# A change to a kernel

A Trainium2 kernel in raw Bass. Each change is traced through the code before it is run; then its result is given, and at the end why.

## The inputs

From the reference program:

~~~python
kernel_name = 'mk_adj_resnorm_d4_adj_r2_c87d3d'
~~~

The reference program's inputs, by name, type and shape:

~~~text
x: float32 [128, 64, 384]
adj: float32 [128, 64, 64]
L0_gnn_Wq: float32 [384, 384]
L0_gnn_Wk: float32 [384, 384]
L0_gnn_Wv: float32 [384, 384]
L0_gnn_bv: float32 [384]
L0_gnn_Wo: float32 [384, 384]
L0_gnn_bo: float32 [384]
L1_gnn_Wq: float32 [384, 384]
L1_gnn_bq: float32 [384]
L1_gnn_Wk: float32 [384, 384]
L1_gnn_bk: float32 [384]
L1_gnn_Wv: float32 [384, 384]
L1_gnn_bv: float32 [384]
L1_gnn_beta: float32 []
L2_gnn_Wl: float32 [2, 384, 384]
L2_gnn_bl: float32 [2, 384]
L2_gnn_Ws: float32 [2, 384, 384]
L2_gnn_bs: float32 [2, 384]
L2_gnn_Wr: float32 [2, 384, 384]
L2_gnn_br: float32 [2, 384]
L2_gnn_ln_w: float32 [2, 384]
L2_gnn_ln_b: float32 [2, 384]
L3_gnn_Wq: float32 [384, 384]
L3_gnn_Wk: float32 [384, 384]
L3_gnn_Wv: float32 [384, 384]
L3_gnn_bv: float32 [384]
L3_gnn_Wo: float32 [384, 384]
L3_gnn_bo: float32 [384]
~~~

## The kernel

This version passes the check below. Parts that the changes do not touch are left out, as marked.

~~~python
from contextlib import ExitStack
import concourse.bass as bass
from concourse import mybir
F32 = mybir.dt.float32
F32R = mybir.dt.float32r
ALU = mybir.AluOpType
ACT = mybir.ActivationFunctionType
AX = mybir.AxisListType
P = 128
NODES = 64
D = 384
KT = D // P
HEADS = 12
PAIRS = HEADS // 2
GPU = P // NODES
UNITS = 4
ROWS = P * UNITS
LN_EPS = 1e-5
LN_EPS_INNER = 1e-12
MASKED = -9000000000000000.0
SPLIT = ((0, 0), (1, 0), (0, 1))
def counted(value):
# ... lines 23 to 29 stand in the diff
    with eng.Fori(1, pairs - 1) as pair:
        for par in range(2):
            group(pair * 2 + par, pair, par)
    for par in range(2):
        group(groups - 2 + par, pairs - 1, par)
class Shared:
    def __init__(self, nc, ctx, first_mats):
        def sb(name, shape, dt=F32):
            return ctx.enter_context(nc.sbuf_tensor(name, shape, dt))
        self.ones = sb("ones", [P, P])
        self.ident = sb("ident", [P, P])
        self.pick = sb("pick", [P, P], F32R)
        self.mhalf = sb("mhalf", [P, 1])
        self.epst = sb("epst", [P, 1])
        self.epsi = sb("epsi", [P, 1])
        self.v2 = [sb(f"v2{b}", [P, UNITS * GPU, PAIRS, 64]) for b in range(2)]
        self.k4 = [sb(f"k4{b}", [P, GPU, KT, 4, NODES]) for b in range(2)]
        self.raw = [sb(f"raw{m}", [P, KT, D]) for m in range(4)]
        self.s_raw = [nc.alloc_semaphore(f"s_raw{m}") for m in range(4)]
        self.loads = [0] * 4
        c_const = nc.alloc_semaphore("c_const")
        c_zero = nc.alloc_semaphore("c_zero")
        c_pick = nc.alloc_semaphore("c_pick")
        with nc.Block() as block:
# ... lines 54 to 57 left out
            def _(pool):
                nc.gpsimd.memset(self.ones[:, :], 1.0).then_inc(c_const, 1)
                nc.gpsimd.memset(self.mhalf[:, :], -0.5).then_inc(c_const, 1)
                nc.gpsimd.memset(self.epst[:, :], LN_EPS).then_inc(c_const, 1)
                nc.gpsimd.memset(self.epsi[:, :], LN_EPS_INNER).then_inc(c_const, 1)
                pool.wait_ge(c_const, 4)
                nc.gpsimd.affine_select(out=self.ident[:, :], in_=self.ones[:, :], compare_op=ALU.is_equal, fill=0.0,
                                        base=0, pattern=[[-1, P]], channel_multiplier=1).then_inc(c_const, 1)
                for b in range(2):
                    nc.gpsimd.memset(self.k4[b][:, :, :, :, :], 0.0).then_inc(c_zero, 1)
            @block.vector
            def _(dve):
                nc.vector.memset(self.pick[:, :].bitcast(F32), 0.0).then_inc(c_pick, 1)
                dve.wait_ge(c_pick, 1)
                dve.wait_ge(c_const, 4)
                for row in (0, 32):
                    nc.vector.tensor_copy(self.pick[row:row + 1, :], self.ones[row:row + 1, :]).then_inc(c_const, 1)
                for b in range(2):
                    nc.vector.memset(self.v2[b][:, :, :, :], 0.0).then_inc(c_zero, 1)
    def load(self, sp, mats, free=None):
        for m, mat in enumerate(mats):
            if free:
                free(m)
            sp.dma_start(self.raw[m][:, :, :], mat.rearrange("(t p) n -> p t n", p=P)).then_inc(self.s_raw[m], 16)
            self.loads[m] += 1
class Pass:
    def __init__(self, nc, ctx, tag):
        self.nc, self.ctx, self.tag, self.sems = nc, ctx, tag, []
    def sb(self, name, shape, dt=F32):
        return self.ctx.enter_context(self.nc.sbuf_tensor(f"{self.tag}_{name}", shape, dt))
    def ps(self, name, shape):
        return self.ctx.enter_context(self.nc.psum_tensor(f"{self.tag}_{name}", shape, F32))
    def sem(self, name):
        self.sems.append(self.nc.alloc_semaphore(f"{self.tag}_{name}"))
        return self.sems[-1]
def attention_pass(nc, tag, src, dst, adj, weights, scale, transposed, wo, bv, bo, beta, edge_factor, groups,
                   shared, next_mats):
    units = groups * UNITS
    mats, row_bias_cols = weights
    NM = len(mats)
    src_g = src.rearrange("(i u p) d -> i p u d", u=UNITS, p=P)
    adj_g = adj.rearrange("(i u p) k -> i p u k", u=UNITS, p=P)
    src_u = src.rearrange("(i u p) d -> i u p d", u=UNITS, p=P)
    dst_u = dst.rearrange("(i u p) d -> i u p d", u=UNITS, p=P)
# ... lines 102 to 113 stand in the diff
        xT = [a.sb(f"xT{b}", [P, 2, KT, ROWS], F32R) for b in range(2)]
        edge = [a.sb(f"edge{b}", [P, UNITS, NODES]) for b in range(2)]
        off = a.sb("off", [P, UNITS, NODES])
        sbias = [a.sb(f"sbias{b}", [P, UNITS, NODES]) for b in range(2)]
        qT = [a.sb(f"qT{b}", [P, KT, ROWS]) for b in range(2)]
        kT = [a.sb(f"kT{b}", [P, KT, ROWS]) for b in range(2)]
        v2, k4 = shared.v2, shared.k4
# ... lines 121 to 123 left out
        pT = [a.sb(f"pT{b}", [P, PAIRS, P]) for b in range(2)]
        oT = [a.sb(f"oT{b}", [P, 2, KT, P], F32R if wo else F32) for b in range(2)]
        xr = [a.sb(f"xr{b}", [P, D]) for b in range(2)]
        res = [a.sb(f"res{b}", [P, D]) for b in range(2)]
        ln = [a.sb(f"ln{b}", [P, 10]) for b in range(2)]
        yo = [a.sb(f"yo{b}", [P, D]) for b in range(2)]
        ps_s = a.ps("ps_s", [P, 2 * 512])
        ps_t = a.ps("ps_t", [P, 2 * 512])
        ps_o = a.ps("ps_o", [P, 512])
        ps_y = a.ps("ps_y", [P, 512])
# ... lines 134 to 140 stand in the diff
        s_xr = [a.sem(f"s_xr{b}") for b in range(2)]
        s_out = [a.sem(f"s_out{b}") for b in range(2)]
        pe_x, pe_p, pe_s, pe_t, pe_o, pe_y = (a.sem(x) for x in ("pe_x", "pe_p", "pe_s", "pe_t", "pe_o", "pe_y"))
        act_x, act_qk, act_v, act_e, act_pT, act_o = (
            a.sem(x) for x in ("act_x", "act_qk", "act_v", "act_e", "act_pT", "act_o"))
        dve_x, dve_off, dve_bias, dve_k4, dve_sc, dve_mx, dve_mn, dve_sum, dve_inv, dve_o = (
            a.sem(x) for x in ("dve_x", "dve_off", "dve_bias", "dve_k4", "dve_sc", "dve_mx", "dve_mn",
# ... lines 148 to 157 stand in the diff
        def exists(i, pos):
            return inside(i + (2 if AHEAD[pos][0] == "x" else 1), groups)
        def bank_of(par, pos):
            return ps_p[(par + pos) % 2]
        def user_before(i, pos):
            while True:
                pos -= 2
                if pos < 0:
                    i, pos = i - 1, pos + len(AHEAD)
                if exists(i, pos) or isinstance(i, int) and i < -1:
                    return i, AHEAD[pos]
        block = ctx.enter_context(nc.Block())
# ... lines 170 to 179 stand in the diff
            if beta is not None:
                sp.dma_start(betas[:, :], beta.to_broadcast([P, 1])).then_inc(s_small, 16)
            sp.dma_start(edge[0][:, :, :], adj_g[0]).then_inc(s_edge[0], 16)
# ... lines 183 to 189 stand in the diff
            def group(i, pair, par):
                for s in range(UNITS):
                    n = i * UNITS + s
                    if s == 0 and inside(i + 1, groups):
                        if counted((i - 1) * UNITS + UNITS):
                            sp.wait_ge(dve_sc, (i - 1) * UNITS + UNITS)
                        sp.dma_start(edge[1 - par][:, :, :], adj_g[i + 1]).then_inc(s_edge[1 - par], 16)
                    if s == 0 and inside(i + 2, groups):
                        sp.wait_ge(pe_x, KT * (i + 2))
                        sp.dma_start(xa[:, :, :], src_g[i + 2]).then_inc(s_xa, 16)
                    if counted(n - 1):
# ... lines 201 to 212 stand in the diff
        def _(pool):
            def rstd(n, b):
                if inside(n, units):
                    pool.wait_ge(dve_mv, n + 1)
# ... lines 217 to 222 stand in the diff
                    rstd(n - 2, b)
                    pool.wait_ge(dve_mx, n + 1)
                    if counted(2 * (n - 1)):
                        pool.wait_ge(pe_t, 2 * (n - 1))
# ... lines 227 to 237 stand in the diff
        def _(pe):
            if transposed:
                for m in range(NM):
                    pe.wait_ge(s_raw[m], loaded[m])
                    for t in range(KT):
# ... lines 243 to 245 left out
                        for o in range(KT):
                            last = nc.tensor.transpose(ps_w[step % 4][:, o * P:(o + 1) * P],
                                                       raw[m][:, o, t * P:(t + 1) * P], ident[:, :])
                        last.then_inc(pe_w, 1)
            def rows_T(g, t, bank):
                for u in range(UNITS):
                    last = nc.tensor.transpose(bank[:, u * P:(u + 1) * P], xa[:, u, t * P:(t + 1) * P], ident[:, :])
                last.then_inc(pe_x, 1)
            def ahead(i, par, pos):
                if not exists(i, pos):
                    return
                bank = bank_of(par, pos)
# ... lines 258 to 261 left out
                elif kind == "v":
                    if counted(UNITS * (at + 1) + o + 1):
                        pe.wait_ge(act_v, UNITS * (at + 1) + o + 1)
# ... lines 265 to 268 left out
                if kind == "x":
                    pe.wait_ge(s_xa, 16 * (i + 3))
                    rows_T(i + 2, o, bank)
                    return
                pe.wait_ge(act_x, KT * (i + 2))
# ... lines 274 to 286 stand in the diff
                        for t in range(KT):
                            last = nc.tensor.matmul(bank[:, :], W[m][:, l, t, o * P:(o + 1) * P], rows[:, r, t, :],
                                                    start=c + t == 0, stop=c == 2 and t == KT - 1)
                last.then_inc(pe_p, 1)
            def scores(n, par, s):
                if not inside(n, units):
# ... lines 293 to 296 left out
                for t in range(KT):
                    for g in range(GPU):
                        c = s * P + g * NODES
                        last = nc.tensor.matmul(ps_s[g * NODES:(g + 1) * NODES, t * 256:(t + 1) * 256],
                                                qT[par][:, t, c:c + NODES], k4[s % 2][:, g, t, :, :],
                                                start=True, stop=True)
                last.then_inc(pe_s, 1)
            def probs_T(n, b):
                if not inside(n, units):
                    return
                pe.wait_ge(pool_p, n + 1)
                for h in range(PAIRS):
                    if h in (0, 4):
                        if counted(2 * n - 1 + (h == 4)):
                            pe.wait_ge(act_pT, 2 * n - 1 + (h == 4))
                    last = nc.tensor.transpose(ps_t[:, h * P:(h + 1) * P], pr[b][:, 2 * h:2 * h + 2, :], ident[:, :])
                    if h in (3, 5):
                        last.then_inc(pe_t, 1)
            def values(n, par, s):
# ... lines 316 to 322 stand in the diff
                    if counted(n):
                        pe.wait_ge(dve_o, n)
                for h in range(PAIRS):
                    for g in range(GPU):
                        r = 64 * (h % 2)
                        last = nc.tensor.matmul(ps_o[r:r + 64, (h // 2) * P + g * NODES:(h // 2) * P + (g + 1) * NODES],
                                                v2[par][:, GPU * s + g, h, :], pT[s % 2][:, h, g * NODES:(g + 1) * NODES],
                                                start=True, stop=True)
                last.then_inc(pe_o, 1)
            def output(n, b):
                if not inside(n, units):
                    return
                pe.wait_ge(act_o, n + 1)
                if counted(n):
                    pe.wait_ge(dve_res, n)
                if wo:
# ... lines 339 to 346 stand in the diff
                last.then_inc(pe_y, 1)
            pe.wait_ge(s_xa, 16)
            pe.wait_ge(dve_w, steps)
            for t in range(KT):
                if t == 2:
# ... lines 352 to 358 left out
            def group(i, pair, par):
# ... lines 360 to 369 left out
            over_groups(pe, groups, group)
# ... lines 371 to 374 left out
        def _(act):
            for step in range(steps):
                m, t = divmod(step, KT)
                if transposed:
                    act.wait_ge(pe_w, step + 1)
                    nc.scalar.activation(W[m][:, 0, t, :], ps_w[step % 4][:, :D], ACT.Copy).then_inc(act_w, 1)
# ... lines 381 to 392 stand in the diff
            def taken(g, gpar, idx, bank):
# ... lines 394 to 402 stand in the diff
                            act.wait_ge(dve_k4, UNITS * (g - 1))
                    out = (qT, kT)[m][gpar][:, o, :]
                    if row_bias_cols:
                        i = nc.scalar.activation(out, bank[:, :], ACT.Identity, bias=qkb[:, m, o:o + 1])
                    else:
                        i = nc.scalar.activation(out, bank[:, :], ACT.Copy)
                    i.then_inc(act_qk, 1)
                else:
# ... lines 411 to 413 left out
                    for g2 in range(GPU):
                        for odd in range(2):
                            got = bank[g2 * NODES:(g2 + 1) * NODES, :D].rearrange("p (h o d) -> p h o d", o=2, d=32)
                            i = nc.scalar.activation(v2[gpar][64 * odd:64 * odd + 64, GPU * u + g2, :, 32 * odd:32 * odd + 32],
                                                     got[:, :, odd, :], ACT.Copy)
                    i.then_inc(act_v, 1)
# ... lines 420 to 433 left out
            def probs_T(n, b):
                if not inside(n, units):
                    return
                for half, (lo, hi) in enumerate(((0, 4), (4, 6))):
                    act.wait_ge(pe_t, 2 * n + half + 1)
                    if counted(n - 1):
                        act.wait_ge(pe_o, n - 1)
                    nc.scalar.activation(pT[b][:, lo:hi, :], ps_t[:, lo * P:hi * P].rearrange("p (h q) -> p h q", q=P),
                                         ACT.Copy).then_inc(act_pT, 1)
            def exp(n, b):
                act.wait_ge(pool_sub, n + 1)
                nc.scalar.activation(pr[b][:, :, :], pr[b][:, :, :], ACT.Exp).then_inc(act_e, 1)
            def values(n, b):
                if not inside(n, units):
# ... lines 448 to 454 left out
                nc.scalar.activation(oT[b][:, 0, :, :], ps_o[:, :D].rearrange("p (t q) -> p t q", q=P),
                                     ACT.Copy).then_inc(act_o, 1)
            def group(i, pair, par):
# ... lines 458 to 465 left out
                    if not BETWEEN[s][0]:
                        exp(n, s % 2)
                    fill(i, par, s, 2)
            over_groups(act, groups, group)
            probs_T(units - 1, 1)
# ... lines 471 to 489 stand in the diff
                                        ALU.subtract).then_inc(dve_x, 1)
            def fill(i, par, s):
                for chunk in BETWEEN[s]:
                    for pos in chunk:
                        kind, t = AHEAD[pos]
                        if kind == "x" and exists(i, pos):
                            rows_T(i + 2, par, t, bank_of(par, pos))
            def edges(g, pair, gpar):
                if not inside(g, groups):
                    return
                dve.wait_ge(s_edge[gpar], 16 * (pair + 1))
                if beta is not None:
# ... lines 502 to 504 left out
                    nc.vector.scalar_tensor_tensor(out=sbias[gpar][:, :, :], in0=edge[gpar][:, :, :], scalar=betas[:, 0:1],
                                                   in1=off[:, :, :], op0=ALU.mult, op1=ALU.add).then_inc(dve_bias, 1)
                else:
                    nc.vector.tensor_scalar(sbias[gpar][:, :, :], edge[gpar][:, :, :], edge_factor, 0.0, ALU.mult, ALU.add).then_inc(dve_bias, 1)
            def spread(n, i, par, s):
                if not inside(n, units):
# ... lines 511 to 514 left out
                for j in range(4):
                    q = slice(32 * j, 32 * j + 32)
                    got = kT[par][q, :, s * P:(s + 1) * P].rearrange("p t (g k) -> p g t k", g=GPU)
                    last = nc.vector.tensor_copy(k4[s % 2][q, :, :, j, :], got)
                last.then_inc(dve_k4, 1)
            def softmax_max(n, par, s):
# ... lines 521 to 523 left out
                if counted(n - 1):
                    dve.wait_ge(pool_sub, n - 1)
                nc.vector.scalar_tensor_tensor(
                    out=sc[b][:, :, :], in0=ps_s[:, :HEADS * NODES].rearrange("p (h k) -> p h k", k=NODES), scalar=scale,
                    in1=sbias[par][:, s, :].unsqueeze(1).to_broadcast([P, HEADS, NODES]), op0=ALU.mult, op1=ALU.add,
                ).then_inc(dve_sc, 1)
                dve.wait_ge(dve_sc, n + 1)
                if counted(n - 1):
                    dve.wait_ge(pool_p, n - 1)
# ... lines 533 to 535 left out
            def softmax_sum(n, s):
                b = s % 2
                dve.wait_ge(act_e, n + 1)
                nc.vector.tensor_reduce(st[b][:, 2, :], pr[b][:, :, :], AX.X, ALU.add).then_inc(dve_sum, 1)
# ... lines 540 to 553 left out
            def low_part(n, b):
                if not inside(n, units) or not wo:
                    return
                dve.wait_ge(act_o, n + 1)
                nc.vector.tensor_tensor(oT[b][:, 1, :, :], ps_o[:, :D].rearrange("p (t q) -> p t q", q=P),
                                        oT[b][:, 0, :, :].bitcast(F32), ALU.subtract).then_inc(dve_o, 1)
            def residual(n, count, b):
# ... lines 561 to 571 stand in the diff
                if not inside(n, units):
                    return
                dve.wait_ge(pool_rs, n + 1)
                dve.wait_ge(dve_mv, n + 1)
                if counted(16 * count):
                    dve.wait_ge(s_out[b], 16 * count)
                nc.vector.tensor_scalar(yo[b][:, :], res[b][:, :], ln[b][:, 6:7], ln[b][:, 9:10], ALU.subtract,
                                        ALU.mult).then_inc(dve_y, 1)
            if row_bias_cols or beta is not None:
                dve.wait_ge(s_small, 16 * n_small)
# ... lines 582 to 590 left out
            def group(i, pair, par):
                ni[0] = i
                for s in range(UNITS):
                    n = i * UNITS + s
                    count = pair * 4 + 2 * par + s // 2 - 1
                    residual(n - 2, count, s % 2)
                    softmax_max(n, par, s)
                    normed(n - 2, count, s % 2)
# ... lines 599 to 602 left out
                    if s == 2:
                        edges(i + 1, pair + (1 if par else 0), 1 - par)
# ... lines 605 to 607 left out
            over_groups(dve, groups, group)
# ... lines 609 to 614 left out
def digcn_pass(nc, tag, src, dst, adj, mats, row_biases, ln_scale, ln_shift, residual_src, groups, shared,
               next_mats):
    units = groups * UNITS
# ... lines 618 to 621 left out
    ends = residual_src is not None
    if ends:
        res_u = residual_src.rearrange("(i u p) d -> i u p d", u=UNITS, p=P)
    with ExitStack() as ctx:
        a = Pass(nc, ctx, tag)
        W = [a.sb(f"w{m}", [P, 2, KT, D], F32R) for m in range(3)]
        ident, ones, pick, raw, s_raw = shared.ident, shared.ones, shared.pick, shared.raw, shared.s_raw
        mhalf, epst, epsi = shared.mhalf, shared.epst, shared.epsi
        loaded = [16 * n for n in shared.loads]
        brow = a.sb("brow", [P, 3, D])
        bround = a.sb("bround", [P, 3, D], F32R)
        bias = a.sb("bias", [P, 3, D], F32R)
        gain = a.sb("gain", [P, D])
        shift = a.sb("shift", [P, D])
        after = a.sb("after", [P, P])
        before = a.sb("before", [P, P])
        same = a.sb("same", [P, NODES])
# ... lines 639 to 641 left out
        half = a.sb("half", [P, UNITS, NODES])
# ... lines 643 to 660 left out
        xr = [a.sb(f"xr{b}", [P, D]) for b in range(2)]
# ... lines 662 to 669 left out
        s_edge = [a.sem(f"s_edge{b}") for b in range(2)]
        s_xr = [a.sem(f"s_xr{b}") for b in range(2)]
        s_out = [a.sem(f"s_out{b}") for b in range(2)]
        s_small, s_xa, c_zero, c_row, c_mask = (a.sem(x) for x in ("s_small", "s_xa", "c_zero", "c_row", "c_mask"))
        pe_w, act_w, dve_w = a.sem("pe_w"), a.sem("act_w"), a.sem("dve_w")
        pe_x, pe_h, pe_u, pe_a, pe_c = (a.sem(x) for x in ("pe_x", "pe_h", "pe_u", "pe_a", "pe_c"))
        act_x, act_h, act_half, act_e, act_a, act_y = (
            a.sem(x) for x in ("act_x", "act_h", "act_half", "act_e", "act_a", "act_y"))
        dve_x, dve_h, dve_u, dve_mx, dve_sum, dve_inv, dve_dsum, dve_deps, dve_rs, dve_attn, dve_wide, dve_dg, dve_part = (
            a.sem(x) for x in ("dve_x", "dve_h", "dve_u", "dve_mx", "dve_sum", "dve_inv", "dve_dsum", "dve_deps",
                               "dve_rs", "dve_attn", "dve_wide", "dve_dg", "dve_part"))
        dve_c, dve_bn, dve_mv, dve_g, dve_o, dve_r, dve_bn2, dve_mv2, dve_y = (
            a.sem(x) for x in ("dve_c", "dve_bn", "dve_mv", "dve_g", "dve_o", "dve_r", "dve_bn2", "dve_mv2", "dve_y"))
        pool_sub, pool_p, pool_d, pool_pick, pool_a, pool_ve, pool_rs, pool_ve2, pool_rs2 = (
            a.sem(x) for x in ("pool_sub", "pool_p", "pool_d", "pool_pick", "pool_a", "pool_ve", "pool_rs", "pool_ve2", "pool_rs2"))
        n_small = 3 * 2 + 2
        steps = 3 * KT
        zeros = 2
        masks = 3
        rows_ready = 3 * 2
# ... lines 690 to 692 left out
        def _(sp):
            sp.dma_start(xa[:, :, :], src_g[0]).then_inc(s_xa, 16)
            sp.dma_start(edge[0][:, :, :], adj_g[0]).then_inc(s_edge[0], 16)
            for j, b in enumerate(row_biases):
                for row in (0, 32):
                    sp.dma_start(brow[row:row + 1, j, :], b).then_inc(s_small, 16)
            sp.dma_start(gain[:, :], ln_scale.to_broadcast([P, D])).then_inc(s_small, 16)
            sp.dma_start(shift[:, :], ln_shift.to_broadcast([P, D])).then_inc(s_small, 16)
            sp.wait_ge(pe_x, KT)
            sp.dma_start(xa[:, :, :], src_g[1]).then_inc(s_xa, 16)
            shared.load(sp, next_mats, lambda m: sp.wait_ge(dve_w, KT * min(m + 1, 3)))
            def store(n, i, s):
                if inside(n, units):
                    sp.wait_ge(dve_y if ends else act_y, n + 1)
                    sp.dma_start(dst_u[i, s], yo[s % 2][:, :]).then_inc(s_out[s % 2], 16)
            def group(i, pair, par):
                for s in range(UNITS):
                    n = i * UNITS + s
                    if s == 1 and inside(i + 1, groups):
# ... lines 712 to 714 left out
                    if s == 1 and inside(i + 2, groups):
                        sp.wait_ge(pe_x, KT * (i + 2))
                        sp.dma_start(xa[:, :, :], src_g[i + 2]).then_inc(s_xa, 16)
                    if ends:
                        if counted(n - 1):
                            sp.wait_ge(dve_r, n - 1)
                        sp.dma_start(xr[s % 2][:, :], res_u[i, s]).then_inc(s_xr[s % 2], 16)
                    if s >= 2:
                        store(n - 2, i, s - 2)
                    else:
                        store(n - 2, i - 1, s + 2)
            over_groups(sp, groups, group)
            store(units - 2, groups - 1, 2)
            store(units - 1, groups - 1, 3)
# ... lines 729 to 731 left out
        def _(pool):
            nc.gpsimd.affine_select(out=after[:, :], in_=ones[:, :], compare_op=ALU.is_gt, fill=0.0,
                                    base=0, pattern=[[-1, P]], channel_multiplier=1).then_inc(c_mask, 1)
            nc.gpsimd.affine_select(out=before[:, :], in_=ones[:, :], compare_op=ALU.is_gt, fill=0.0,
                                    base=0, pattern=[[1, P]], channel_multiplier=-1).then_inc(c_mask, 1)
            nc.gpsimd.tensor_tensor(same[:, :], ident[:, 0:NODES], ident[:, NODES:P], ALU.add).then_inc(c_mask, 1)
            def attention(g, gpar, step):
                if not inside(g, groups):
                    return
                if step == 0:
                    pool.wait_ge(dve_mx, g + 1)
                    nc.gpsimd.tensor_tensor(u1[:, :, :], u0[:, :, :], st[:, 0, :].unsqueeze(2).to_broadcast([P, UNITS, NODES]),
                                            ALU.subtract).then_inc(pool_sub, 1)
                elif step == 1:
                    pool.wait_ge(dve_inv, g + 1)
                    nc.gpsimd.tensor_tensor(u3[:, :, :], u2[:, :, :], st[:, 2, :].unsqueeze(2).to_broadcast([P, UNITS, NODES]),
                                            ALU.mult).then_inc(pool_p, 1)
                    pool.wait_ge(pool_p, g + 1)
                    pool.wait_ge(s_edge[gpar], 16 * (gpair(g, gpar) + 1))
                    nc.gpsimd.tensor_tensor(u4[:, :, :], u3[:, :, :], edge[gpar][:, :, :], ALU.mult).then_inc(pool_d, 1)
                elif step == 2:
                    pool.wait_ge(dve_attn, g + 1)
                    pool.wait_ge(c_mask, masks)
                    nc.gpsimd.tensor_tensor(u6[:, :, :], u5[:, :, :], same[:, :].unsqueeze(1).to_broadcast([P, UNITS, NODES]),
                                            ALU.mult).then_inc(pool_pick, 1)
                else:
                    for m in range(2):
                        pool.wait_ge(act_a, 2 * g + m + 1)
                        nc.gpsimd.tensor_tensor(aT[gpar][:, m, 1, :, :], part[m][:, :, :],
                                                aT[gpar][:, m, 0, :, :].bitcast(F32), ALU.subtract).then_inc(pool_a, 1)
# ... lines 762 to 764 left out
            def rstd(n, b, eps, at, ready, ve, rs):
                if inside(n, units):
                    pool.wait_ge(ready, n + 1)
                    nc.gpsimd.tensor_tensor(ln[b][:, at + 2:at + 3], ln[b][:, at + 1:at + 2], eps[:, :], ALU.add).then_inc(ve, 1)
                    pool.wait_ge(ve, n + 1)
                    nc.gpsimd.tensor_tensor(ln[b][:, at + 3:at + 4], ln[b][:, at + 2:at + 3], mhalf[:, :], ALU.pow).then_inc(rs, 1)
            for step in range(4):
                attention(0, 0, step)
            def group(i, pair, par):
                pi[0] = pair
                for s in range(UNITS):
                    n = i * UNITS + s
                    if ends:
                        rstd(n - 2, s % 2, epst, 16, dve_mv2, pool_ve2, pool_rs2)
                    rstd(n - 1, (s - 1) % 2, epsi, 6, dve_mv, pool_ve, pool_rs)
                    for step in ((), (0,), (1, 2), (3,))[s]:
                        attention(i + 1, 1 - par, step)
            over_groups(pool, groups, group)
            rstd(units - 1, 1, epsi, 6, dve_mv, pool_ve, pool_rs)
            if ends:
                rstd(units - 2, 0, epst, 16, dve_mv2, pool_ve2, pool_rs2)
                rstd(units - 1, 1, epst, 16, dve_mv2, pool_ve2, pool_rs2)
        @block.tensor
        def _(pe):
            for m in range(3):
                pe.wait_ge(s_raw[m], loaded[m])
                for t in range(KT):
# ... lines 792 to 794 left out
                    for o in range(KT):
                        last = nc.tensor.transpose(ps_w[step % 4][:, o * P:(o + 1) * P],
                                                   raw[m][:, o, t * P:(t + 1) * P], ident[:, :])
                    last.then_inc(pe_w, 1)
            def rows_T(g, tiles=range(KT)):
                if not inside(g, groups):
                    return
                pe.wait_ge(s_xa, 16 * (g + 1))
                for t in tiles:
                    if counted(KT * g + t):
                        pe.wait_ge(dve_x, KT * g + t)
                    for u in range(UNITS):
                        last = nc.tensor.transpose(ps_x[:, u * P:(u + 1) * P], xa[:, u, t * P:(t + 1) * P], ident[:, :])
                    last.then_inc(pe_x, 1)
            def products(g, gpar):
                if not inside(g, groups):
# ... lines 811 to 815 left out
                for u in range(UNITS):
                    q = slice(u * P, (u + 1) * P)
                    for c in range(2):
                        for t in range(KT):
                            last = nc.tensor.matmul(ps_u[:, u * 256:(u + 1) * 256], hT[gpar][:, c, t, q],
                                                    hT[gpar][:, :, t, q], start=c + t == 0, stop=c == 1 and t == KT - 1)
                last.then_inc(pe_u, 1)
            def attention_T(g):
                if not inside(g, groups):
# ... lines 825 to 828 left out
                for u in range(UNITS):
                    last = nc.tensor.transpose(ps_a[:, u * P:(u + 1) * P], wide[:, u, :], ident[:, :])
                last.then_inc(pe_a, 1)
            def project(n, gpar, s, m):
# ... lines 833 to 838 left out
                for c, (l, r) in enumerate(SPLIT):
                    for t in range(KT):
                        nc.tensor.matmul(ps_h[m][:, :D], hT[gpar][:, l, t, s * P:(s + 1) * P], W[m][:, r, t, :],
                                         start=c + t == 0, stop=False)
                nc.tensor.matmul(ps_h[m][:, :D], pick[:, :], bias[:, m, :], start=False, stop=True).then_inc(pe_h, 1)
            def context(n, gpar, s):
                if not inside(n, units):
# ... lines 846 to 853 left out
                for m in range(2):
                    for c, (l, r) in enumerate(SPLIT):
                        last = nc.tensor.matmul(ps_c[:, :D], aT[gpar][:, m, l, s, :], hp[s % 2][:, m, r, :],
                                                start=m + c == 0, stop=m == 1 and c == 2)
                last.then_inc(pe_c, 1)
            ga = [0]
            pe.wait_ge(act_w, steps)
            pe.wait_ge(dve_w, steps)
            rows_T(0)
            products(0, 0)
            pe.wait_ge(c_zero, zeros)
            attention_T(0)
            pe.wait_ge(c_row, rows_ready)
            def group(i, pair, par):
# ... lines 868 to 885 left out
            over_groups(pe, groups, group)
# ... lines 887 to 889 left out
        def _(act):
            for step in range(steps):
                m, t = divmod(step, KT)
                act.wait_ge(pe_w, step + 1)
                nc.scalar.activation(W[m][:, 0, t, :], ps_w[step % 4][:, :D], ACT.Copy).then_inc(act_w, 1)
            act.wait_ge(s_small, 16 * n_small)
            act.wait_ge(c_zero, zeros)
            for j in range(3):
                nc.scalar.activation(bias[0:1, j, :], brow[0:1, j, :], ACT.Copy).then_inc(c_row, 1)
                nc.scalar.activation(bround[32:33, j, :], brow[32:33, j, :], ACT.Copy).then_inc(act_w, 1)
            def rows_T(g, gpar, tiles=range(KT)):
                if not inside(g, groups):
                    return
                for t in tiles:
                    act.wait_ge(pe_x, KT * g + t + 1)
                    nc.scalar.activation(hT[gpar][:, 0, t, :], ps_x[:, :], ACT.Copy).then_inc(act_x, 1)
            def attention(g, gpar, step):
                if not inside(g, groups):
                    return
                if step == 0:
# ... lines 910 to 912 left out
                    for b in range(GPU):
                        q = slice(b * NODES, (b + 1) * NODES)
                        nc.scalar.activation(half[q, :, :], ps_u[q, :].rearrange("p (u c) -> p u c", u=UNITS)[
                            :, :, P + b * NODES:P + (b + 1) * NODES], ACT.Copy).then_inc(act_half, 1)
                elif step == 1:
                    act.wait_ge(pool_sub, g + 1)
                    nc.scalar.activation(u2[:, :, :], u1[:, :, :], ACT.Exp, scale=float(D) ** -0.5).then_inc(act_e, 1)
                else:
                    for m in range(2):
                        act.wait_ge(dve_part, 2 * g + m + 1)
                        nc.scalar.activation(aT[gpar][:, m, 0, :, :], part[m][:, :, :], ACT.Copy).then_inc(act_a, 1)
            def left_right(n, b, m):
# ... lines 925 to 927 left out
                nc.scalar.activation(hp[b][:, m, 0, :], ps_h[m][:, :D], ACT.Copy).then_inc(act_h, 1)
            def relu(n, count, b):
                if inside(n, units) and not ends:
                    act.wait_ge(dve_o, n + 1)
                    if counted(16 * count):
                        act.wait_ge(s_out[b], 16 * count)
# ... lines 934 to 937 left out
            def group(i, pair, par):
                for s in range(UNITS):
# ... lines 940 to 948 left out
                    relu(n - 2, pair * 4 + 2 * par + s // 2 - 1, b)
# ... lines 950 to 953 left out
                    nc.scalar.activation(hs[b][:, :], ps_h[SELF][:, :D], ACT.Copy, scale=diag[par][:, s:s + 1]).then_inc(act_h, 1)
# ... lines 955 to 958 left out
            over_groups(act, groups, group)
# ... lines 960 to 962 left out
        def _(dve):
            nc.vector.memset(bias[:, :, :].bitcast(F32), 0.0).then_inc(c_zero, 1)
            nc.vector.memset(wide[:, :, :], 0.0).then_inc(c_zero, 1)
            for step in range(steps):
                m, t = divmod(step, KT)
                dve.wait_ge(act_w, step + 1)
                nc.vector.tensor_tensor(W[m][:, 1, t, :], ps_w[step % 4][:, :D], W[m][:, 0, t, :].bitcast(F32),
                                        ALU.subtract).then_inc(dve_w, 1)
            dve.wait_ge(act_w, steps + 3)
            dve.wait_ge(s_small, 16 * n_small)
            for j in range(3):
                nc.vector.tensor_tensor(bias[32:33, j, :], brow[32:33, j, :], bround[32:33, j, :].bitcast(F32),
                                        ALU.subtract).then_inc(c_row, 1)
            dve.wait_ge(c_mask, masks)
            def rows_T(g, gpar, tiles=range(KT)):
                if not inside(g, groups):
                    return
                for t in tiles:
                    dve.wait_ge(act_x, KT * g + t + 1)
                    nc.vector.tensor_tensor(hT[gpar][:, 1, t, :], ps_x[:, :], hT[gpar][:, 0, t, :].bitcast(F32),
                                            ALU.subtract).then_inc(dve_x, 1)
            def attention(g, gpar, step):
                if not inside(g, groups):
                    return
                if step == 0:
                    dve.wait_ge(act_half, 2 * (g + 1))
                    dve.wait_ge(pool_sub, g)
                    for b in range(GPU):
                        q = slice(b * NODES, (b + 1) * NODES)
                        nc.vector.tensor_tensor(u0[q, :, :], ps_u[q, :].rearrange("p (u c) -> p u c", u=UNITS)[
                            :, :, b * NODES:(b + 1) * NODES], half[q, :, :], ALU.add).then_inc(dve_u, 1)
                    dve.wait_ge(dve_u, 2 * (g + 1))
                    nc.vector.tensor_reduce(st[:, 0, :], u0[:, :, :], AX.X, ALU.max).then_inc(dve_mx, 1)
                elif step == 1:
                    dve.wait_ge(act_e, g + 1)
                    nc.vector.tensor_reduce(st[:, 1, :], u2[:, :, :], AX.X, ALU.add).then_inc(dve_sum, 1)
                    dve.wait_ge(dve_sum, g + 1)
                    nc.vector.reciprocal(st[:, 2, :], st[:, 1, :]).then_inc(dve_inv, 1)
                elif step == 2:
                    dve.wait_ge(pool_d, g + 1)
                    nc.vector.tensor_reduce(st[:, 3, :], u4[:, :, :], AX.X, ALU.add).then_inc(dve_dsum, 1)
                    dve.wait_ge(dve_dsum, g + 1)
                    nc.vector.tensor_scalar(st[:, 4, :], st[:, 3, :], 1e-10, 0.0, ALU.add, ALU.add).then_inc(dve_deps, 1)
# ... lines 1006 to 1010 left out
                    nc.vector.tensor_tensor(u5[:, :, :], u4[:, :, :], st[:, 5, :].unsqueeze(2).to_broadcast([P, UNITS, NODES]),
                                            ALU.mult).then_inc(dve_attn, 1)
                    dve.wait_ge(dve_attn, g + 1)
                    for b in range(GPU):
                        q = slice(b * NODES, (b + 1) * NODES)
                        nc.vector.tensor_copy(wide[q, :, b * NODES:(b + 1) * NODES], u5[q, :, :]).then_inc(dve_wide, 1)
                elif step == 3:
                    dve.wait_ge(pool_pick, g + 1)
                    nc.vector.tensor_reduce(diag[gpar][:, :], u6[:, :, :], AX.X, ALU.add).then_inc(dve_dg, 1)
                else:
# ... lines 1021 to 1023 left out
                    for m, mask in enumerate((after, before)):
                        nc.vector.tensor_tensor(part[m][:, :, :], ps_a[:, :].rearrange("p (u q) -> p u q", u=UNITS),
                                                mask[:, :].unsqueeze(1).to_broadcast([P, UNITS, P]), ALU.mult).then_inc(dve_part, 1)
            def left_right(n, b, m):
                dve.wait_ge(act_h, 3 * n + m + 1)
                nc.vector.tensor_tensor(hp[b][:, m, 1, :], ps_h[m][:, :D], hp[b][:, m, 0, :].bitcast(F32),
                                        ALU.subtract).then_inc(dve_h, 1)
            def context(n, b):
                if not inside(n, units):
# ... lines 1033 to 1035 left out
                nc.vector.tensor_tensor(c0[b][:, :], ps_c[:, :D], hs[b][:, :], ALU.add).then_inc(dve_c, 1)
                dve.wait_ge(dve_c, n + 1)
                nc.vector.bn_stats(ln[b][:, 0:6], c0[b][:, :]).then_inc(dve_bn, 1)
                dve.wait_ge(c_zero, 1)
                dve.wait_ge(dve_bn, n + 1)
                nc.vector.bn_aggr(ln[b][:, 6:8], ln[b][:, 0:6]).then_inc(dve_mv, 1)
            def inner_norm(n, count, b):
                if not inside(n, units):
                    return
                dve.wait_ge(dve_mv, n + 1)
                nc.vector.scalar_tensor_tensor(out=c1[b][:, :], in0=c0[b][:, :], scalar=ln[b][:, 6:7], in1=gain[:, :],
                                               op0=ALU.subtract, op1=ALU.mult).then_inc(dve_g, 1)
                dve.wait_ge(dve_g, n + 1)
                dve.wait_ge(pool_rs, n + 1)
# ... lines 1050 to 1052 left out
                nc.vector.scalar_tensor_tensor(out=c2[b][:, :], in0=c1[b][:, :], scalar=ln[b][:, 9:10], in1=shift[:, :],
                                               op0=ALU.mult, op1=ALU.add).then_inc(dve_o, 1)
                if ends:
                    dve.wait_ge(dve_o, n + 1)
                    dve.wait_ge(s_xr[b], 16 * (count + 1))
                    nc.vector.scalar_tensor_tensor(out=c3[b][:, :], in0=c2[b][:, :], scalar=0.0, in1=xr[b][:, :],
                                                   op0=ALU.max, op1=ALU.add).then_inc(dve_r, 1)
                    dve.wait_ge(dve_r, n + 1)
                    nc.vector.bn_stats(ln[b][:, 10:16], c3[b][:, :]).then_inc(dve_bn2, 1)
                    dve.wait_ge(c_zero, 1)
                    dve.wait_ge(dve_bn2, n + 1)
                    nc.vector.bn_aggr(ln[b][:, 16:18], ln[b][:, 10:16]).then_inc(dve_mv2, 1)
            def normed(n, count, b):
                if not inside(n, units) or not ends:
                    return
                dve.wait_ge(pool_rs2, n + 1)
                if counted(16 * count):
                    dve.wait_ge(s_out[b], 16 * count)
                nc.vector.tensor_scalar(yo[b][:, :], c3[b][:, :], ln[b][:, 16:17], ln[b][:, 19:20], ALU.subtract,
# ... lines 1072 to 1075 left out
            def group(i, pair, par):
                for s in range(UNITS):
# ... lines 1078 to 1090 left out
                    normed(n - 2, pair * 4 + 2 * par + s // 2 - 1, b)
# ... lines 1092 to 1103 left out
def graph_layers(nc, ins, out):
# ... lines 1105 to 1107 left out
    groups = x.shape[0] // ROWS
# ... lines 1109 to 1116 left out
    shared = Shared(nc, ctx, w0)
# ... lines 1118 to 1148 left out
~~~

## The check

Each version is built for the chip and then run in the instruction-level simulator with its race detector on. The run must end, and the outputs must be finite and agree with the reference within bounds. A version can fail by a data race, a semaphore race, a deadlock, NaN or inf, wrong values, a read of memory that it has not written, or a refusal by the build. The simulator fills memory that was never written with NaN and refuses most reads of bytes that still belong to an earlier tile. The race detector takes semaphore waits and drains, with what follows from them, as order. Queue order serves between TensorE's matmuls and transposes, except in the row-tile case below; on another engine it does not order a compute instruction's write after an earlier compute instruction's read, whatever the distance. It also counts as data races, when nothing orders them, two engines on one PSUM bank and 32-partition quadrant, reads included; two matmuls from different row tiles of one tiling mode into one bank and quadrant; and two Pool instructions in which different Q7 cores both read or both write the same 16 partitions, the cores being counted from each operand's start partition. A wait on an engine's compute instruction covers its earlier compute instructions. Most reads of SBUF or PSUM bytes last written under another tensor's name are refused, padding included.

## Change 1, to the kernel above

~~~diff
--- before.py
+++ after.py
@@ -23,7 +23,7 @@
     return not isinstance(value, int) or value > 0
 def inside(index, count):
     return not isinstance(index, int) or 0 <= index < count
-def over_groups(eng, groups, group, peel_first=True):
+def over_groups(eng, groups, group):
     pairs = groups // 2
     for par in range(2):
         group(par, 0, par)
@@ -102,12 +102,11 @@
     with ExitStack() as ctx:
         a = Pass(nc, ctx, tag)
         W = [a.sb(f"w{m}", [P, 2, KT, D], F32R) for m in range(NM)]
-        ident, ones, pick, raw, s_raw = shared.ident, shared.ones, shared.pick, shared.raw, shared.s_raw
-        mhalf, epst, epsi = shared.mhalf, shared.epst, shared.epsi
+        ident, raw, s_raw = shared.ident, shared.raw, shared.s_raw
+        mhalf, epst = shared.mhalf, shared.epst
         loaded = [16 * n for n in shared.loads]
-        brow = a.sb("brow", [P, 2, D])
-        bround = a.sb("bround", [P, 2, D], F32R)
-        bias = a.sb("bias", [P, 2, D], F32R)
+        bvs = a.sb("bvs", [P, D])
+        bos = a.sb("bos", [P, D])
         qkb = a.sb("qkb", [P, 2, KT])
         betas = a.sb("betas", [P, 1])
         xa = a.sb("xa", [P, UNITS, D])
@@ -134,7 +133,6 @@
         ps_p = [a.ps(f"ps_p{b}", [P, 512]) for b in range(2)]
         ps_w = [*ps_p, ps_o, ps_y]
         s_small = a.sem("s_small")
-        c_zero, c_row = a.sem("c_zero"), a.sem("c_row")
         pe_w, act_w, dve_w = a.sem("pe_w"), a.sem("act_w"), a.sem("dve_w")
         s_xa = a.sem("s_xa")
         s_edge = [a.sem(f"s_edge{b}") for b in range(2)]
@@ -148,10 +146,10 @@
                                "dve_sum", "dve_inv", "dve_o"))
         dve_m0, dve_rinv, dve_res, dve_bn, dve_mv, dve_y = (
             a.sem(x) for x in ("dve_m0", "dve_rinv", "dve_res", "dve_bn", "dve_mv", "dve_y"))
-        pool_sub, pool_p, pool_ve, pool_rs = (a.sem(x) for x in ("pool_sub", "pool_p", "pool_ve", "pool_rs"))
-        n_small = sum(x is not None for x in (bv, bo)) * 2 + (2 if row_bias_cols else 0) + (beta is not None)
+        pool_sub, pool_p, pool_ve, pool_rs, pool_v, pool_xr = (
+            a.sem(x) for x in ("pool_sub", "pool_p", "pool_ve", "pool_rs", "pool_v", "pool_xr"))
+        n_small = sum(x is not None for x in (bv, bo)) + (2 if row_bias_cols else 0) + (beta is not None)
         steps = NM * KT
-        rows_ready = 2 * sum(x is not None for x in (bv, bo))
         AHEAD = (("q", 0), ("x", 0), ("q", 1), ("q", 2), ("x", 1), ("k", 0), ("k", 1), ("k", 2), ("x", 2),
                  ("v", 0), ("v", 1), ("v", 2), ("v", 3))
         BETWEEN = (((), (0,), (1, 2)), ((), (3,), (4, 5)), ((6,), (7,), (8, 9)), ((10,), (11,), (12,)))
@@ -170,10 +168,9 @@
         @block.sync
         def _(sp):
             sp.dma_start(xa[:, :, :], src_g[0]).then_inc(s_xa, 16)
-            for j, b in enumerate((bv, bo)):
+            for on_all, b in ((bvs, bv), (bos, bo)):
                 if b is not None:
-                    for row in (0, 32):
-                        sp.dma_start(brow[row:row + 1, j, :], b.rearrange("(a d) -> a d", a=1)).then_inc(s_small, 16)
+                    sp.dma_start(on_all[:, :], b.rearrange("(a d) -> a d", a=1).to_broadcast([P, D])).then_inc(s_small, 16)
             for j, b in enumerate(row_bias_cols or ()):
                 sp.dma_start(qkb[:, j, :], b.rearrange("(t p) -> p t", p=P),
                              allow_slow_non_contiguous=True).then_inc(s_small, 16)
@@ -183,7 +180,7 @@
             sp.wait_ge(pe_x, KT)
             sp.dma_start(xa[:, :, :], src_g[1]).then_inc(s_xa, 16)
             shared.load(sp, next_mats, lambda m: sp.wait_ge(dve_w, KT * min(m + 1, NM)))
-            def store(n, i, s, half):
+            def store(n, i, s):
                 if inside(n, units):
                     sp.wait_ge(dve_y, n + 1)
                     sp.dma_start(dst_u[i, s], yo[s % 2][:, :]).then_inc(s_out[s % 2], 16)
@@ -201,12 +198,12 @@
                         sp.wait_ge(dve_res, n - 1)
                     sp.dma_start(xr[s % 2][:, :], src_u[i, s]).then_inc(s_xr[s % 2], 16)
                     if s >= 2:
-                        store(n - 2, i, s - 2, None)
+                        store(n - 2, i, s - 2)
                     else:
-                        store(n - 2, i - 1, s + 2, None)
+                        store(n - 2, i - 1, s + 2)
             over_groups(sp, groups, group)
-            store(units - 2, groups - 1, 2, None)
-            store(units - 1, groups - 1, 3, None)
+            store(units - 2, groups - 1, 2)
+            store(units - 1, groups - 1, 3)
             for b in range(2):
                 sp.wait_ge(s_out[b], 16 * (units // 2))
         @block.gpsimd
@@ -217,6 +214,20 @@
                     nc.gpsimd.tensor_tensor(ln[b][:, 8:9], ln[b][:, 7:8], epst[:, :], ALU.add).then_inc(pool_ve, 1)
                     pool.wait_ge(pool_ve, n + 1)
                     nc.gpsimd.tensor_tensor(ln[b][:, 9:10], ln[b][:, 8:9], mhalf[:, :], ALU.pow).then_inc(pool_rs, 1)
+            def value_bias(n, par, s):
+                pool.wait_ge(act_v, n + 1)
+                for odd in range(2):
+                    keys = slice(64 * odd, 64 * odd + 64)
+                    got = v2[par][keys, GPU * s:GPU * s + GPU, :, 32 * odd:32 * odd + 32]
+                    b = bvs[keys, :].rearrange("p (h o d) -> p h o d", o=2, d=32)[:, :, odd, :]
+                    last = nc.gpsimd.tensor_tensor(got, got, b.unsqueeze(1).to_broadcast([64, GPU, PAIRS, 32]), ALU.add)
+                last.then_inc(pool_v, 1)
+            def output_bias(n, count, b):
+                if not inside(n, units) or bo is None:
+                    return
+                pool.wait_ge(s_xr[b], 16 * (count + 1))
+                nc.gpsimd.tensor_tensor(xr[b][:, :], xr[b][:, :], bos[:, :], ALU.add).then_inc(pool_xr, 1)
+            pool.wait_ge(s_small, 16 * n_small)
             def group(i, pair, par):
                 for s in range(UNITS):
                     n, b = i * UNITS + s, s % 2
@@ -227,11 +238,14 @@
                     nc.gpsimd.tensor_tensor(pr[b][:, :, :], sc[b][:, :, :],
                                             st[b][:, 0, :].unsqueeze(2).to_broadcast([P, HEADS, NODES]),
                                             ALU.subtract).then_inc(pool_sub, 1)
+                    value_bias(n, par, s)
+                    output_bias(n - 1, pair * 4 + 2 * par + (s - 1) // 2, (s - 1) % 2)
                     pool.wait_ge(dve_rinv, n + 1)
                     nc.gpsimd.tensor_tensor(pr[b][:, :, :], pr[b][:, :, :],
                                             st[b][:, 5, :].unsqueeze(2).to_broadcast([P, HEADS, NODES]),
                                             ALU.mult).then_inc(pool_p, 1)
             over_groups(pool, groups, group)
+            output_bias(units - 1, units // 2 - 1, 1)
             rstd(units - 2, 0)
             rstd(units - 1, 1)
         @block.tensor
@@ -274,13 +288,10 @@
                 pe.wait_ge(dve_x, KT * (i + 2))
                 rows = xT[1 - par]
                 if kind == "v":
-                    if o == 0:
-                        pe.wait_ge(c_row, rows_ready)
                     for c, (l, r) in enumerate(SPLIT):
                         for t in range(KT):
                             last = nc.tensor.matmul(bank[:, :D], rows[:, l, t, o * P:(o + 1) * P], W[2][:, r, t, :],
-                                                    start=c + t == 0, stop=False)
-                    last = nc.tensor.matmul(bank[:, :D], pick[:, :], bias[:, 0, :], start=False, stop=True)
+                                                    start=c + t == 0, stop=c == 2 and t == KT - 1)
                 else:
                     m = "qk".index(kind)
                     for c, (l, r) in enumerate(SPLIT):
@@ -316,7 +327,7 @@
                 if not inside(n, units):
                     return
                 pe.wait_ge(act_pT, 2 * (n + 1))
-                pe.wait_ge(act_v, n + 1)
+                pe.wait_ge(pool_v, n + 1)
                 if counted(n):
                     pe.wait_ge(act_o, n)
                 if wo:
@@ -339,8 +350,8 @@
                     pe.wait_ge(dve_o, n + 1)
                     for c, (l, r) in enumerate(SPLIT):
                         for t in range(KT):
-                            nc.tensor.matmul(ps_y[:, :D], oT[b][:, l, t, :], W[3][:, r, t, :], start=c + t == 0, stop=False)
-                    last = nc.tensor.matmul(ps_y[:, :D], pick[:, :], bias[:, 1, :], start=False, stop=True)
+                            last = nc.tensor.matmul(ps_y[:, :D], oT[b][:, l, t, :], W[3][:, r, t, :],
+                                                    start=c + t == 0, stop=c == 2 and t == KT - 1)
                 else:
                     for t in range(KT):
                         last = nc.tensor.transpose(ps_y[:, t * P:(t + 1) * P], oT[b][:, 0, t, :], ident[:, :])
@@ -381,12 +392,8 @@
                 else:
                     act.wait_ge(s_raw[m], loaded[m])
                     nc.scalar.activation(W[m][:, 0, t, :], raw[m][:, t, :], ACT.Copy).then_inc(act_w, 1)
-            act.wait_ge(s_small, 16 * n_small)
-            act.wait_ge(c_zero, 1)
-            for j, b in enumerate((bv, bo)):
-                if b is not None:
-                    nc.scalar.activation(bias[0:1, j, :], brow[0:1, j, :], ACT.Copy).then_inc(c_row, 1)
-                    nc.scalar.activation(bround[32:33, j, :], brow[32:33, j, :], ACT.Copy).then_inc(act_w, 1)
+            if row_bias_cols:
+                act.wait_ge(s_small, 16 * n_small)
             def rows_T(g, gpar, t, bank):
                 act.wait_ge(pe_x, KT * g + t + 1)
                 nc.scalar.activation(xT[gpar][:, 0, t, :], bank[:, :], ACT.Copy).then_inc(act_x, 1)
@@ -394,9 +401,7 @@
                 act.wait_ge(pe_p, 10 * g + idx + 1)
                 if idx < 6:
                     m, o = divmod(idx, 3)
-                    if not inside(g - 2, groups):
-                        pass
-                    else:
+                    if inside(g - 2, groups):
                         if counted(UNITS * (g - 1)):
                             act.wait_ge(pe_s, UNITS * (g - 1))
                         if counted(UNITS * (g - 1)):
@@ -471,19 +476,12 @@
             values(units - 1, 1)
         @block.vector
         def _(dve):
-            nc.vector.memset(bias[:, :, :].bitcast(F32), 0.0).then_inc(c_zero, 1)
             for step in range(steps):
                 m, t = divmod(step, KT)
                 dve.wait_ge(act_w, step + 1)
                 got = ps_w[step % 4][:, :D] if transposed else raw[m][:, t, :]
                 nc.vector.tensor_tensor(W[m][:, 1, t, :], got, W[m][:, 0, t, :].bitcast(F32),
                                         ALU.subtract).then_inc(dve_w, 1)
-            rows = [j for j, b in enumerate((bv, bo)) if b is not None]
-            if counted(steps + len(rows)):
-                dve.wait_ge(act_w, steps + len(rows))
-            for j in rows:
-                nc.vector.tensor_tensor(bias[32:33, j, :], brow[32:33, j, :], bround[32:33, j, :].bitcast(F32),
-                                        ALU.subtract).then_inc(c_row, 1)
             def rows_T(g, gpar, t, bank):
                 dve.wait_ge(act_x, KT * g + t + 1)
                 nc.vector.tensor_tensor(xT[gpar][:, 1, t, :], bank[:, :], xT[gpar][:, 0, t, :].bitcast(F32),
@@ -561,11 +559,14 @@
                 if not inside(n, units):
                     return
                 dve.wait_ge(pe_y, n + 1)
-                dve.wait_ge(s_xr[b], 16 * (count + 1))
+                if bo is None:
+                    dve.wait_ge(s_xr[b], 16 * (count + 1))
+                else:
+                    dve.wait_ge(pool_xr, n + 1)
                 nc.vector.tensor_tensor(res[b][:, :], ps_y[:, :D], xr[b][:, :], ALU.add).then_inc(dve_res, 1)
                 dve.wait_ge(dve_res, n + 1)
                 nc.vector.bn_stats(ln[b][:, 0:6], res[b][:, :]).then_inc(dve_bn, 1)
-                dve.wait_ge(c_zero, 1)
+                dve.wait_ge(s_small, 16)
                 dve.wait_ge(dve_bn, n + 1)
                 nc.vector.bn_aggr(ln[b][:, 6:8], ln[b][:, 0:6]).then_inc(dve_mv, 1)
             def normed(n, count, b):
~~~

### Trace

1. The hunks, in order.
- `over_groups` loses an unused parameter.
- `brow`, `bround`, `bias` are replaced by `bvs`, `bos` [128, 384] fp32.
- `c_zero`, `c_row` are removed from the attention pass.
- `pool_v`, `pool_xr` are added; `n_small` counts one DMA per bias; `rows_ready` goes.
- SP broadcasts `bv`, `bo` into `bvs`, `bos` on `s_small`.
- `store` loses an unused argument, with its callers.
- Pool gains `value_bias` (in place on `v2[par]`), `output_bias` (in place on `xr[b]`), a wait on `s_small`, and their calls.
- PE drops the `pick` matmuls on `bank` and `ps_y`; `values` waits on `pool_v` in place of `act_v`.
- ACT drops the bias copies; its `s_small` wait depends on `row_bias_cols`; `taken` is only restructured.
- DVE drops the `bias` memset and low parts; `residual` waits on `pool_xr`; `dve.wait_ge(c_zero, 1)` becomes `dve.wait_ge(s_small, 16)`.

2. The count on `s_small`. With `bv`, `bo`, `row_bias_cols` and `beta` all given, SP issues 1 + 1 + 2 + 1 = 5 DMAs and `n_small` = 2 + 2 + 1 = 5, so the total is 80. With `bv` alone, one DMA, total 16. The waits at `16 * n_small` on Pool, ACT and DVE match the total in each case. SBUF shrinks from 3 × 3072 to 2 × 1536 bytes per partition.

3. The new line `dve.wait_ge(s_small, 16)` in `residual`. Can different increments meet it? The small DMAs are issued back to back on SP with no wait between them. The Trainium skill, "DMA: Bandwidth & Descriptors", states that two DMAs in flight on one semaphore can fill each other's count, and that completion is not FIFO per issuing engine. So with `n_small` ≥ 2 the value 16 names no particular DMA.
What precedes the wait on DVE? `if row_bias_cols or beta is not None: dve.wait_ge(s_small, 16 * n_small)` stands before the group loop. In such a pass every increment has landed first. Otherwise `n_small` is the number of biases.
- `bv` alone: total 16, one DMA, the wait is exact.
- `bv` and `bo`: total 32. DVE has just passed `pool_xr` ≥ n + 1, raised by a Pool instruction issued after `pool.wait_ge(s_small, 16 * n_small)`. Both DMAs are thus complete before the wait is reached.
Without `bo` the same chain also runs through `pe_y`, `act_o`, `pe_o`, `pool_v`. The semaphore is at its final value whenever this wait executes, so no schedule lets a different increment release it. The threshold remains an intermediate value, 16 of up to 80. The Trainium skill does not say how the detector judges such a threshold once the full count is already ordered before it. The old `c_zero` wait guarded only the removed memset.

4. `value_bias` has no test of `bv is None`, while `output_bias` tests `bo`. Is `bvs` ever read unwritten? The old PE code added `bias[:, 0, :]` always, zero from the memset where `bv` was absent. The new code writes `bvs` only `if b is not None`. A pass without `bv` would read unwritten `bvs` at n = 0; with `n_small` = 0 the wait for 16 could never be met either. The callers in `graph_layers` are left out, so whether such a pass exists is not shown.

5. Operands of `value_bias`. For odd = 0, output and both inputs start at partition 0; for odd = 1, all three start at 64. `got` is [64, 2, 6, 32], and the broadcast of `b` [64, 6, 32] gives [64, 2, 6, 32]. All are SBUF fp32, legal on Pool. The columns match ACT's write: `v2[gpar][64 * odd:..., GPU * u + g2, :, 32 * odd:...]` from `got[:, :, odd, :]` with the same `(h o d)` split. The zero halves of `v2` stay untouched, so each value element gains `bv[h*64 + odd*32 + d]` once, since ACT rewrites the slot every second group.

6. The Q7 rule on the two instructions of `value_bias`. Counted from each operand's start, partitions 0–15 fall to core 0 for odd = 0, and partitions 64–79 fall to core 0 for odd = 1. The two touch partitions 0–63 and 64–127: disjoint, in `v2` and in `bvs`.
The neighbours are full-width. Just before stands the subtract `pr[b] = sc[b] - st`, 128 partitions from 0, where partitions 64–79 belong to core 4. The check counts as a race "two Pool instructions in which different Q7 cores both read or both write the same 16 partitions". The odd = 1 add writes partitions 64–79 of `v2` by core 0, the subtract writes partitions 64–79 of `pr[b]` by core 4. The rule names partitions, not bytes.

7. Is the pair ordered? At n = 0 Pool issues the subtract (`pool_sub` → 1), then `pool.wait_ge(act_v, 1)`, then odd 0, odd 1. `act_v` ≥ 1 comes from ACT's copy of unit 0's values, made ahead of the group: `exists` places "v" one group ahead. It cannot follow from `pool_sub`, for `exp` waits on `pool_sub` but `act_v` = 1 needs none of it. No wait on `pool_sub` appears on Pool. The subtract and the odd = 1 add are unordered, both reading and both writing partitions 64–127 under shifted cores.
After it: at n = 1 `output_bias(0, ...)` waits only on `s_xr[0]` ≥ 16, then writes `xr[0]` on 128 partitions, again unordered with odd = 1. The multiply waits on `dve_rinv`, which follows `act_e` and `pool_sub` but not `pool_v`. Every printed Pool compute instruction of the earlier version starts all operands at partition 0, so this is the first shifted one. The Trainium skill, "GPSIMD Engine Reference", adds that consecutive Pool instructions are no barrier between cores. The conflict arises on every schedule, at n = 0.

8. Reuse of `v2`. ACT's rewrite for group g + 2 must follow Pool's add and PE's read. PE reads after `pool_v` ≥ n + 1, so a wait on `pe_o` covers both; ACT's wait lines 411–413 are left out. `pool_v` rides on the last add and covers the first.

9. `output_bias` counts. n = 0: n − 1 = −1, skipped. n = 1: unit 0, count 0, b 0, wait 16. n = 2: unit 1, b 1, wait 16. n = 4 (par 1, s 0): count 2 − 1 = 1, b 1, unit 3, wait 32, the second load of `xr[1]`. n = 8: count 4 − 1 = 3, unit 7, wait 64. Last: unit units − 1, wait 16 × units/2. SP reloads `xr[b]` for unit n after `dve_res` ≥ n − 1, which follows `pool_xr` ≥ n − 1. No cycle: `residual(n - 2)` needs an add issued in Pool's step n − 1, and `xr` of unit n − 1 needs only `residual(n - 3)`.

10. PE groups keep `start` on the first matmul and gain `stop` on the last. `act_w` now ends at `steps`, and the wait for more is removed with it.

11. Weighing. The core shift in steps 6–7 is shown by printed lines and met in the first unit, on every schedule. The unguarded `bvs` read depends on unseen callers. The wait at 16 on `s_small` comes later and is covered by the full count. The forecast is a data race between the odd = 1 add of `value_bias` and its full-width Pool neighbours.

Verdict before the run: it fails with a data race (chance of passing: 22 in 100).

### Result

The version failed with a data race.

~~~text
RaceCondition: Serialization hazard (Pool instruction with Q7 core 4 reading SBUF partitions 64-79 then Pool instruction with Q7 core 0 reading SBUF partitions 64-79): the earlier instruction is Pool instruction #14 and engine Pool is only synchronized with Pool instructions through #12 when the current instruction issues; two Q7 cores both reading, or both writing, the same 16 SBUF partitions at the same time can corrupt data and hang the Pool engine (seen on trn2 hardware). Make the Pool engine wait for the earlier instruction's completion before it issues the current one.
Earlier instruction:
I-322 :  PL TensorTensor wait:S[l0_dve_mx]>=1 out=[dt.float32@l0_pr0_set:[[768, 128], [1, 768]]] in=[dt.float32@l0_sc0_set:[[768, 128], [1, 768]], dt.float32@l0_st0_set:[[72, 128], [1, 12], [0, 64]]] op=AluOpType.subtract  update:S[l0_pool_sub]++1
Current instruction:
I-325 :  PL TensorTensor out=[dt.float32@v20_set+196640:[[3072, 64], [64, 12], [1, 32]]] in=[dt.float32@v20_set+196640:[[3072, 64], [64, 12], [1, 32]], dt.float32@l0_bvs_set+24608:[[384, 64], [0, 2], [64, 6], [1, 32]]] op=AluOpType.add  update:S[l0_pool_v]++1
~~~

## Trying a fix

Step 7 found this: I-322, the `pool_sub` subtract, has core 4 on partitions 64-79, where I-325, the odd = 1 add, has core 0. Waits belong on both sides of the add. Step 3's count of 16 on `s_small` is made the full one as well.

~~~diff
--- before.py
+++ after.py
@@ -216,4 +216,5 @@
                     nc.gpsimd.tensor_tensor(ln[b][:, 9:10], ln[b][:, 8:9], mhalf[:, :], ALU.pow).then_inc(pool_rs, 1)
             def value_bias(n, par, s):
+                pool.wait_ge(pool_sub, n + 1)
                 pool.wait_ge(act_v, n + 1)
                 for odd in range(2):
@@ -223,4 +224,5 @@
                     last = nc.gpsimd.tensor_tensor(got, got, b.unsqueeze(1).to_broadcast([64, GPU, PAIRS, 32]), ALU.add)
                 last.then_inc(pool_v, 1)
+                pool.wait_ge(pool_v, n + 1)
             def output_bias(n, count, b):
                 if not inside(n, units) or bo is None:
@@ -567,5 +569,5 @@
                 dve.wait_ge(dve_res, n + 1)
                 nc.vector.bn_stats(ln[b][:, 0:6], res[b][:, :]).then_inc(dve_bn, 1)
-                dve.wait_ge(s_small, 16)
+                dve.wait_ge(s_small, 16 * n_small)
                 dve.wait_ge(dve_bn, n + 1)
                 nc.vector.bn_aggr(ln[b][:, 6:8], ln[b][:, 0:6]).then_inc(dve_mv, 1)
~~~

The wait on `pool_sub` covers every earlier Pool instruction before the shifted add, and the wait on `pool_v` covers that add before `output_bias` or the multiply. Both counts reach n + 1 from work already issued, so neither can deadlock. The full `s_small` count leaves no increment uncounted. The remaining risks are a pass without `bv` and the left-out waits before ACT rewrites `v2`; both seem smaller than the fault removed. Chance of passing: 85 in 100.

The patched version passed the check.

The run confirms that the two waits order the shifted add against its Pool neighbours; the patched version was not run on a chip. It cures the fault and keeps both biases on Pool. It gives up the overlap of the `odd = 0` add with the subtract, which share a core mapping; a wait inside the loop, before `odd = 1` alone, would keep it. No run tried that placement, the `s_small` line alone or either wait alone. The wait on `pool_sub` does not cover the `odd = 0` add, which comes between it and the shifted add; that add lies on partitions 0-63, so it needs no order against the shifted one.

## Why change 1 failed

The rule comes from the check and the message: two unordered Pool instructions race when different Q7 cores, counted from each operand's start partition, both read or both write the same 16 partitions. Before the change, the printed Pool compute instructions all started at partition 0, so each core kept its own partitions and needed no wait for this.

The message says that the overlap can corrupt data and hang the engine, as seen on trn2.

The trace in hindsight. The forecast before the first run was right: steps 6 and 7 decided it and hold.

Step 7's claim that `act_v` does not follow `pool_sub` rested partly on left-out ACT lines; the message confirms it for unit 0. Step 3's chain through `act_o` and step 8 also rested on left-out lines.

The runs do not show how the detector would judge the wait for 16 of step 3: the failing run stopped at the Pool race, and the patched version waits for the full count. By step 3 that count is already ordered before the wait, so the line does not change when DVE goes on. Step 4 is closed by the pass: a pass without `bv` would have read `bvs` unwritten.

To carry over. When a change adds a Pool instruction, count the Q7 cores from the start partition of each operand and compare them with the Pool instructions before and after it that no wait orders against it, even those on other tensors. Where different cores both read or both write the same 16 partitions, the later instruction must wait for the completion of the earlier one.
